# A change to a kernel

A Trainium2 kernel in raw Bass. Each change is traced through the code before it is run; then its result is given, and at the end why.

## The inputs

From the reference program:

~~~python
kernel_name = 'mk_pixart_resid_d4_seqx_r8_c10e00'
~~~

The reference program's inputs, by name, type and shape:

~~~text
x: float32 [64, 64, 128]
ctx_1024: float32 [64, 64, 128]
condB_tau: float32 [64]
fside_BxS2_0: float32 [64, 64]
condB_pt: float32 [64]
_lenS2: int32 [64]
L0_xcond_Wq: float32 [128, 128]
L0_xcond_bq: float32 [128]
L0_xcond_Wk: float32 [128, 128]
L0_xcond_bk: float32 [128]
L0_xcond_Wv: float32 [128, 128]
L0_xcond_bv: float32 [128]
L0_xcond_Wo: float32 [128, 128]
L0_xcond_bo: float32 [128]
L0_ffn_g_info: float32 [12, 2, 128]
L0_ffn_W_qkv: float32 [128, 384]
L0_ffn_W_proj: float32 [128, 128]
L0_ffn_b_proj: float32 [128]
L1_xcond_Wq: float32 [128, 128]
L1_xcond_bq: float32 [128]
L1_xcond_Wk: float32 [128, 128]
L1_xcond_bk: float32 [128]
L1_xcond_Wv: float32 [128, 128]
L1_xcond_bv: float32 [128]
L1_xcond_Wo: float32 [128, 128]
L1_xcond_bo: float32 [128]
L1_ffn_Wg: float32 [128, 8]
L1_ffn_We: float32 [128, 128]
L1_ffn_be: float32 [128]
L2_xcond_W_a: float32 [128, 128]
L2_xcond_W_c: float32 [128, 256]
L2_ffn_gate_w: float32 [128, 8]
L2_ffn_sh_gate: float32 [128, 256]
L2_ffn_sh_up: float32 [128, 256]
L2_ffn_sh_down: float32 [256, 128]
L2_ffn_rt_gate: float32 [8, 128, 256]
L2_ffn_rt_up: float32 [8, 128, 256]
L2_ffn_rt_down: float32 [8, 256, 128]
L3_xcond_Wq: float32 [128, 128]
L3_xcond_bq: float32 [128]
L3_xcond_Wk: float32 [128, 128]
L3_xcond_bk: float32 [128]
L3_xcond_Wv: float32 [128, 128]
L3_xcond_bv: float32 [128]
L3_xcond_Wo: float32 [128, 128]
L3_xcond_bo: float32 [128]
L3_ffn_Wr: float32 [8, 128]
L3_ffn_br: float32 [8]
L3_ffn_W1: float32 [8, 512, 128]
L3_ffn_b1: float32 [8, 512]
L3_ffn_W2: float32 [8, 128, 512]
L3_ffn_b2: float32 [8, 128]
~~~

## The kernel

This version passes the check below. Parts that the changes do not touch are left out, as marked.

~~~python
from contextlib import ExitStack
import numpy as np
import concourse.bass as bass
from concourse import mybir
from concourse.alu_op_type import AluOpType as ALU
ACT = mybir.ActivationFunctionType
AX = mybir.AxisListType
F32 = mybir.dt.float32
BF16 = mybir.dt.bfloat16
I32 = mybir.dt.int32
U32 = mybir.dt.uint32
STOP_AFTER = 99
B, S, D = 64, 64, 128
H, E = 16, 8
G = H // 2
TOK = B * S
TILES = TOK // 128
CHUNK = 512
CHUNKS = TOK // CHUNK
TPC = CHUNK // 128
BPC = CHUNK // S
REG = 5
EPS = 1e-5
VW = E * 2 + 1
NE = 8
CAP = TOK // NE
# ... lines 27 to 33 stand in the diff
    fold = (p[:, None] % S == np.arange(S)[None, :]).astype(np.float32)
    is_reg = (np.arange(S) < REG)[None, :]
    cst = np.concatenate([
        np.eye(128), fold, fold * np.where(is_reg, 0.5, 1.0), np.zeros((128, 64)),
        head[:, None] % 2 == np.arange(2)[None, :], pair[:, None] % 2 == np.arange(2)[None, :],
        pair[:, None] == np.arange(G)[None, :],
        p[:, None] // S == pair[None, :] % 2, p[:, None] // S == np.arange(G)[None, :] % 2,
        np.zeros((128, 112)), head[:, None] == np.arange(H)[None, :], np.zeros((128, 112)),
        head[:, None] == p[None, :] % H, (p[:, None] // H == np.arange(CHUNKS)[None, :]) / H,
        np.repeat(NE - np.arange(NE), TILES)[None, :] + 0 * p[:, None],
        np.tile(np.arange(TILES) > 0, NE)[None, :] + 0 * p[:, None],
        p[:, None] <= p[None, :],
        np.arange(S)[None, :] + 0 * p[:, None], p[:, None] % S,
# ... lines 47 to 52 stand in the diff
    if not isinstance(value, int) or value > 0:
        eng.wait_ge(semaphore, value)
def pipeline(eng, count, period, lag, step):
    first = -(-max(lag + 1, period) // period)
    for k in range(first * period):
        step(k, k // period, k % period, lambda l, k=k: k - l >= 0)
    with eng.Fori(first, count // period) as turn:
        for u in range(period):
            step(turn * period + u, turn, u, lambda l: True)
    for k in range(count, count + lag):
        step(k, k // period, k % period, lambda l, k=k: k - l < count)
def build(nc, a, out):
    ctx = ExitStack()
    with ctx:
        def sb(name, shape, dt=F32):
            return ctx.enter_context(nc.sbuf_tensor(name, shape, dt))
        def pb(name):
            return ctx.enter_context(nc.psum_tensor(name, [128, 512], F32))
        def sem(name):
# ... lines 72 to 78 stand in the diff
        cst = sb("cst", [128, CST_COLS])
        ident = cst[:, 0:128]
        fold2 = cst[:, 128:192]
        fold_self = cst[:, 192:256]
        hp_mask = cst[:, 320:322]
        g2_mask = cst[:, 322:324]
        g_mask = cst[:, 324:332]
        v_mask = cst[:, 332:460]
        v_ones = cst[:, 460:468]
        heads_pad = cst[:, 468:708]
        heads_rep = cst[:, 708:836]
        mean_h = cst[:, 836:844]
        first_w = cst[:, 844:1100]
        not_first = cst[:, 1100:1356]
        upto = cst[:, 1356:1484]
        idx_row = cst[:, 1484:1548]
        idx_col = cst[:, 1548:1549]
        half_f = cst[0:2, 1549:1677]
# ... lines 97 to 102 stand in the diff
        ext = sb("ext", [CHUNKS, 6])
        clsb = sb("clsb", [CHUNKS, 3, CHUNK], BF16)
        neg_class = sb("neg_class", [2, H * REG], BF16)
        reg_den = [sb(f"reg_den{i}", [128, 2, 4]) for i in range(2)]
        reg_out = sb("reg_out", [128, B, REG])
# ... lines 108 to 113 left out
        xn = sb("xn", [128, TPC, D])
        xts = [sb(f"xts{i}", [128, CHUNK]) for i in range(2)]
# ... lines 116 to 119 left out
        rows_sb = sb("rows_sb", [65, TOK], BF16)
        addR = rows_sb[0:3, :]
        clsrow = rows_sb[32:33, :]
        maskR = sb("maskR", [3, TOK], BF16)
# ... lines 124 to 129 left out
        mx = [sb(f"mx{i}", [128, G]) for i in range(2)]
        Pr = [sb(f"Pr{i}", [128, 512]) for i in range(2)]
        Pt = [sb(f"Pt{i}", [128, 512]) for i in range(2)]
# ... lines 133 to 139 stand in the diff
        logit = sb("logit", [128, NE, TILES])
        oh = sb("oh", [128, NE, TILES])
        rt = sb("rt", [128, 4, NE, TILES])
# ... lines 143 to 154 left out
        sc2 = [sb(f"sc2{i}", [128, CHUNK]) for i in range(2)]
# ... lines 156 to 163 left out
        dest = sb("dest", [128, TILES], U32)
        ei = sb("ei", [128, 2, NE], I32)
        ef = sb("ef", [128, 3, NE])
        slots = sb("slots", [128, SLOTS, NE])
# ... lines 168 to 174 stand in the diff
        b1r = maskR[0:3, :]
# ... lines 176 to 183 stand in the diff
        psT = pb("psT")
        psY = pb("psY")
        x_loaded = sem("x_loaded")
# ... lines 187 to 232 left out
        slot_free = sem("slot_free")
# ... lines 234 to 266 left out
        zero_ready = sem("zero_ready")
        zeroed = sem("zeroed")
        xn_kept = sem("xn_kept")
        place_step = sem("place_step")
        score_act = sem("score_act")
# ... lines 272 to 278 stand in the diff
        sh_gate = sem("sh_gate")
        sh_up = sem("sh_up")
        sh_act = sem("sh_act")
# ... lines 282 to 284 left out
        e_turned = sem("e_turned")
        e_xT = sem("e_xT")
        e_hidden = sem("e_hidden")
        e_act = sem("e_act")
        e_h = sem("e_h")
        e_hturned = sem("e_hturned")
# ... lines 291 to 297 stand in the diff
        ones_again = sem("ones_again")
        routed_added = sem("routed_added")
        PLACE_STEPS = [0, 12, 24]
# ... lines 301 to 330 left out
        MOE = [(5, 256, SLOTS, 0), (7, 512, SLOTS, SLOTS)]
# ... lines 332 to 337 left out
        def _(sp):
            sp.dma_start(ctxT[:, 0:1024], a["ctxT"][:, 0:1024]).then_inc(ctx_first, 16)
            sp.dma_start(cst[:, :], a["cst"]).then_inc(cst_loaded, 16)
# ... lines 341 to 348 left out
            sp.dma_start(be[:, :], a["L1_ffn_be"].broadcast_to([128, D])).then_inc(w1f_loaded, 16)
# ... lines 350 to 352 left out
            for h in range(2):
                sp.dma_start(gcols[64 * h:64 * h + 64, 0, :], a["pt2"][h:h + 1, :].broadcast_to([64, TILES])).then_inc(l2_loaded, 16)
            sp.dma_start(rw[:, 0, :], a["L2_ffn_gate_w"]).then_inc(mw_loaded, 16)
# ... lines 356 to 363 stand in the diff
                sp.dma_start(addR[j:j + 1, :].rearrange("o (b k) -> o b k", b=B), dlb[:, j, :]).then_inc(rows_moved, 16)
            sp.wait_ge(rows_moved, 48)
            sp.dma_start(dl[:, 1, :], a["L3_ffn_b1"]).then_inc(b_loaded, 16)
# ... lines 367 to 372 left out
            if STOP_AFTER >= 5:
                sp.wait_ge(win_step, 7)
                sp.wait_ge(win_filled, 1)
                for j in range(2):
# ... lines 377 to 383 stand in the diff
                if m == 0:
                    sp.wait_ge(pv_ready, units_before[3])
                    w_in = wv[:, 0:(NE + 1) * 512]
# ... lines 387 to 408 left out
                                     a["L3_ffn_W2T"][e].rearrange("e (j p) d -> p e j d", p=128)).then_inc(experts_loaded, 16)
                sp.wait_ge(scattered, 16 * TILES * (m + 1))
# ... lines 411 to 423 stand in the diff
                mixture(1)
            final_x = min(STOP_AFTER, 8)
# ... lines 426 to 434 left out
        def _(pool):
            for i in range(2):
                pool.memset(on[i][:, :, :], 0.0).then_inc(consts_ready, 1)
# ... lines 438 to 444 stand in the diff
                             v_ones.unsqueeze(1).broadcast_to([128, B, G])).then_inc(consts_ready, 1)
            def attention(l):
                wb = units_before[l]
                def step(k, turn, u, live):
# ... lines 449 to 451 left out
                    pool.sem_inc(slot_free, 1)
                    pool.tensor_tensor(
                        kbd[s][:, :].rearrange("p (g k) -> p g k", g=G),
                        KT[:, bass.ds(at, S)].unsqueeze(1).broadcast_to([128, G, S]),
                        g_mask[:, :].unsqueeze(2).broadcast_to([128, G, S]), ALU.mult).then_inc(staged, 1)
                    pool.tensor_tensor(
                        qbd[s][:, :].rearrange("p (g k) -> p g k", g=2),
                        QT[:, bass.ds(at, S)].unsqueeze(1).broadcast_to([128, 2, S]),
                        hp_mask[:, :].unsqueeze(2).broadcast_to([128, 2, S]), ALU.mult).then_inc(staged, 1)
# ... lines 461 to 469 left out
                pipeline(pool, B, 4, 0, step)
# ... lines 471 to 475 left out
            def classes():
# ... lines 477 to 479 left out
                pool.memset(by_batch(clsb[:, 1, :])[:, :, 0:REG], 0.0).then_inc(sim_pool, 1)
                pool.wait_ge(sim_step, 6)
                pool.partition_all_reduce(ext[:, 2:4], ext[:, 0:2], CHUNKS, bass.bass_isa.ReduceOp.max).then_inc(sim_pool, 2)
            def registers():
                def step(k, turn, u, live):
                    s, r = u, (u + 1) % 2
                    if live(0):
                        wait_reuse(pool, reg_scores, k - 1)
                        pool.sem_inc(slot_free, 1)
                        pool.tensor_tensor(
                            kbd[s][:, 0:4 * H * REG].rearrange("p (b h q) -> p b h q", b=4, h=H),
                            QT[:, bass.ds(k * 4 * S, 4 * S)].rearrange("p (b s) -> p b s", b=4)[:, :, 0:REG]
                            .unsqueeze(2).broadcast_to([128, 4, H, REG]),
                            heads_pad[:, 112:128].unsqueeze(1).unsqueeze(3).broadcast_to([128, 4, H, REG]),
                            ALU.mult).then_inc(reg_staged, 1)
                    if live(1):
                        wait_reuse(pool, reg_turned, k - 2)
                        pool.wait_ge(reg_rden, k)
                        pool.sem_inc(slot_free, 1)
                        pool.tensor_tensor(
                            th[r][0:H * REG, :].rearrange("p (b j s) -> p b j s", b=4, j=2),
                            Pr[r][0:H * REG, 0:4 * S].rearrange("p (b s) -> p b s", b=4).unsqueeze(2)
                            .broadcast_to([H * REG, 4, 2, S]),
                            reg_den[r][0:H * REG, 1, :].unsqueeze(2).unsqueeze(3).broadcast_to([H * REG, 4, 2, S]),
                            ALU.mult).then_inc(reg_probs, 1)
                pool.wait_ge(sim_step, 10)
                pipeline(pool, REG_STEPS, 2, 1, step)
# ... lines 507 to 516 left out
            if STOP_AFTER >= 5:
                pool.wait_ge(scores_ready, units_before[2])
                pool.memset(maskR[0:2, :], -4.0 * BIG).then_inc(win_filled, 1)
# ... lines 520 to 526 stand in the diff
                    pool.wait_ge(xt_ready, CHUNKS * 4 + k + 1)
                    pool.sem_inc(slot_free, 1)
                    pool.tensor_copy(xt2[u], xts[u][:, :]).then_inc(x2_copied, 1)
                pipeline(pool, CHUNKS, 2, 0, keep_xt)
            def mixture(m):
                ln, F, tiles, before = MOE[m]
                if m == 0:
                    pool.wait_ge(cx_in_psum, CHUNKS)
# ... lines 535 to 560 stand in the diff
                pool.wait_ge(e_hidden, MOE[0][2])
                pool.wait_ge(e_out, MOE[0][2])
                pool.tensor_copy(VB[:, :, :].rearrange("p b (g w) -> p b g w", w=VW)[:, :, :, VW - 1],
                                 v_ones.unsqueeze(1).broadcast_to([128, B, G])).then_inc(ones_again, 1)
# ... lines 565 to 568 left out
        def _(v):
# ... lines 570 to 645 left out
            def prepare(l, ln, tau):
                def step(k, turn, u, live):
                    s = u % 2
                    if live(0):
                        v.wait_ge(xt_in_psum, CHUNKS * ln + k + 1)
                        v.tensor_copy(xts[s][:, :], (psT, psY)[s][:, :]).then_inc(xt_ready, 1)
# ... lines 652 to 667 left out
            def attention(l):
# ... lines 669 to 671 left out
                def step(k, turn, u, live):
                    if masked and live(0):
                        wait_reuse(v, scores_ready, wb + k - 1)
                        v.tensor_copy(addL[u % 2][0:1, :].rearrange("o (j s) -> o j s", j=2),
                                      clsrow[:, bass.ds(k * S, S)]
                                      .unsqueeze(1).broadcast_to([1, 2, S])).then_inc(class_staged, 1)
# ... lines 678 to 688 left out
                    if u % 2 == 0 and live(4):
# ... lines 690 to 695 left out
                        v.reciprocal(rden[:, :].unsqueeze(2), oo[:, :, VW - 1:VW]).then_inc(rden_ready, 1)
# ... lines 697 to 704 left out
                    if u % 2 == 1 and live(7):
# ... lines 706 to 709 left out
                        v.tensor_tensor(xt, psY[:, 0:128], xt, ALU.add).then_inc(x_updated, 1)
# ... lines 711 to 713 left out
            def classes():
# ... lines 715 to 719 left out
                v.tensor_copy(n2g[:, :], psY[:, 0:1]).then_inc(sim_step, 1)
# ... lines 721 to 746 left out
                for j, c in ((0, 0.0), (2, 1.0)):
                    v.memset(by_batch(clsb[:, j, :])[:, :, 0:REG], c).then_inc(sim_step, 1)
            def registers():
                rows = slice(0, H * REG)
                def step(k, turn, u, live):
                    s, r = u, (u + 1) % 2
                    if live(0):
# ... lines 754 to 756 left out
                        v.tensor_reduce(mx[s][rows, 0:4], sc, AX.X, ALU.max).then_inc(reg_max, 1)
# ... lines 758 to 762 left out
                    if live(1):
# ... lines 764 to 768 left out
                        v.reciprocal(reg_den[r][rows, 1, :], reg_den[r][rows, 0, :]).then_inc(reg_rden, 1)
                    if live(3):
                        v.wait_ge(reg_pv, k - 2)
                        wait_reuse(v, reg_folded, k - 4)
                        v.tensor_tensor(sc2[r][rows, :].rearrange("p (b c) -> p b c", b=4),
                                        psO[r][rows, :].rearrange("p (b c) -> p b c", b=4),
                                        own_head.unsqueeze(1).broadcast_to([H * REG, 4, 128]), ALU.mult).then_inc(reg_masked, 1)
                    if live(4):
                        v.wait_ge(reg_folded, k - 3)
                        v.tensor_copy(reg_out[:, bass.ds((k - 4) * 4, 4), :].rearrange("p b q -> p (b q)"),
                                      (psT, psY)[s][:, 0:4 * REG]).then_inc(reg_kept, 1)
# ... lines 780 to 805 left out
            def xt_evac(ln, k, u):
                v.wait_ge(xt_in_psum, CHUNKS * ln + k + 1)
                v.tensor_copy(xts[u][:, :], (psT, psY)[u][:, :]).then_inc(xt_ready, 1)
# ... lines 809 to 838 left out
            def mixture1():
                norms(3)
                def step(k, turn, u, live):
                    if live(0):
                        xt_evac(3, k, u)
                    if live(1):
# ... lines 845 to 848 left out
                        v.tensor_tensor(Yt[:, bass.ds((k - 1) * CHUNK, CHUNK)].rearrange("p (t d) -> p t d", d=D),
                                        psS[r][:, :].rearrange("p (t d) -> p t d", d=D),
                                        be[:, :].unsqueeze(1).broadcast_to([128, TPC, D]), ALU.add).then_inc(y_kept, 1)
# ... lines 852 to 864 left out
                def update(k, turn, u, live):
                    if live(0):
                        v.wait_ge(y_gated, TPC * (k + 1))
                        xc = X[:, bass.ds(k * TPC, TPC), :].rearrange("p t d -> p (t d)")
                        v.tensor_tensor(xc, Yt[:, bass.ds(k * CHUNK, CHUNK)], xc, ALU.add).then_inc(x_updated, TPC)
# ... lines 870 to 873 left out
            def attention2():
                norms(4)
                def step(k, turn, u, live):
                    s, r = u, (u + 1) % 2
                    if live(4):
                        v.wait_ge(th_ready, k - 3)
                        xc = X[:, bass.ds((k - 4) * TPC, TPC), :].rearrange("p t d -> p (t d)")
                        v.tensor_tensor(xc, th[s][:, :], xc, ALU.add).then_inc(x_updated, TPC)
# ... lines 882 to 884 left out
                    if live(0):
# ... lines 886 to 889 left out
                        v.tensor_copy(KT[:, bass.ds(k * CHUNK, CHUNK)], psP[0][:, :]).then_inc(a_ready, 1)
                    if live(2):
# ... lines 892 to 896 left out
                        v.tensor_tensor(cx[s][:, :].rearrange("p (t d) -> p t d", d=D),
                                        psO[0][:, :].rearrange("p (t d) -> p t d", d=D),
                                        den[s][:, 1, :].unsqueeze(2).broadcast_to([128, TPC, D]), ALU.mult).then_inc(cx_ready, 1)
# ... lines 900 to 904 left out
                pipeline(v, CHUNKS, 2, 5, step)
            if STOP_AFTER >= 4:
                mixture1()
            def mixture(m):
                ln, F, tiles, before = MOE[m]
                norms(ln)
                v.wait_ge(mw_loaded, 48)
                def step(k, turn, u, live):
# ... lines 913 to 916 left out
                    if live(1):
                        r = (u + 1) % 2
                        if m == 0:
                            v.wait_ge(xt_ready, CHUNKS * ln + k)
                            v.tensor_copy(KT[:, bass.ds((k - 1) * CHUNK, CHUNK)], xts[r][:, :]).then_inc(xT_kept, 1)
# ... lines 922 to 926 left out
                        else:
                            v.tensor_tensor(dst, src, rb[:, :].unsqueeze(2).broadcast_to([128, NE, TPC]), ALU.add).then_inc(logit_ready, 1)
                pipeline(v, CHUNKS, 2, 1, step)
# ... lines 930 to 943 left out
                done(v.tensor_tensor(slots[:, :, :], slot_no.unsqueeze(2).broadcast_to([128, SLOTS, NE]),
                                     ef[:, 1, :].unsqueeze(1).broadcast_to([128, SLOTS, NE]), ALU.is_ge))
# ... lines 946 to 948 left out
                done(v.scalar_tensor_tensor(rt[:, 0, :, :], ef[:, 2, :].unsqueeze(2).broadcast_to([128, NE, TILES]), 128.0,
# ... lines 950 to 956 left out
                done(v.tensor_copy(dest[:, :], gate[:, 2, :]))
# ... lines 958 to 968 left out
                        v.tensor_tensor(xc, psO[(u + 1) % 2][:, :], xc, ALU.add).then_inc(sh_added, 1)
                if m == 0:
# ... lines 971 to 976 stand in the diff
                        v.tensor_copy(xT[s], (psT, psY)[s][:, 0:128]).then_inc(e_xT, 1)
                    if live(1):
                        r = (s + 1) % 2
                        if m == 0:
                            v.wait_ge(e_act, before + k)
                            wait_reuse(v, e_hturned, before + k - 2)
                            v.tensor_tensor(hb[r][:, 0:F], act2[r][:, 0:F], psS[r][:, F:2 * F], ALU.mult).then_inc(e_h, 1)
                    if live(2):
                        v.wait_ge(e_hturned, before + k - 1)
                        wait_reuse(v, e_out, before + k - 3)
                        v.tensor_copy(hT[s][:, 0:F], psP[s][:, 0:F]).then_inc(e_hT, 1)
                pipeline(v, tiles, 8, 2, expert_step)
                if m == 0:
# ... lines 990 to 996 stand in the diff
                        v.tensor_tensor(xc, QT[:, bass.ds(k * CHUNK, CHUNK)], xc, ALU.add).then_inc(x_updated, TPC)
                    if m == 0 and live(1):
                        for t in range(TPC):
                            tile_stats(6, (k - 1) * TPC + t)
                pipeline(v, CHUNKS, 2, 1, update)
# ... lines 1002 to 1015 left out
        def _(act):
            act.dma_start(W[0][:, :, :], a["W"][0].rearrange("j d e -> d j e")).then_inc(w0_loaded, 16)
            act.dma_start(bqkv[:, :, :].rearrange("p l j -> p (l j)"), a["bqkv"]).then_inc(w0_loaded, 16)
            act.dma_start(tau_b[:, :], a["condB_tau"].rearrange("(o b) -> o b", o=1).broadcast_to([128, B])).then_inc(side_loaded, 16)
            act.dma_start(gcol[:, 0:1], a["g_first"]).then_inc(g_loaded, 16)
            act.dma_start(dl[:, 0, :], a["fside_BxS2_0"]).then_inc(side_loaded, 16)
            act.dma_start(bo[:, :, :].rearrange("p l d -> p (l d)"), a["bo"].broadcast_to([128, 4 * D])).then_inc(w_loaded, 16)
# ... lines 1023 to 1030 left out
            def normalise(ln, k):
                wait_reuse(act, xt_in_psum, CHUNKS * ln + k)
                for j in range(TPC):
                    t = k * TPC + j
                    act.activation(xn[:, j, :], X[:, bass.ds(t, 1), :].rearrange("p o d -> p (o d)"),
                                   ACT.Identity, bias=nmr[:, bass.ds(t, 1)],
                                   scale=rstd[:, bass.ds(t, 1)]).then_inc(xn_ready, 1)
            def double(l, c, src, slot):
                wait_reuse(act, v_proj, 2 * (CHUNKS * l + c - 1))
                act.activation(xd[slot][:, :, :, :], src.rearrange("p (b s) -> p b s", b=BPC).unsqueeze(2)
                               .broadcast_to([128, BPC, 2, S]), ACT.Copy).then_inc(doubled, 1)
            def take_keys(l, c, slot):
                act.wait_ge(k_proj, CHUNKS * l + c + 1)
                act.activation(KT[:, bass.ds(c * CHUNK, CHUNK)], psP[slot][:, :], ACT.Identity,
                               bias=bqkv[:, l, 1:2]).then_inc(k_ready, 1)
            def keys(l):
                def step(k, turn, u, live):
                    if live(0):
                        if l == 0:
                            act.wait_ge(ctx_first if isinstance(k, int) and k < 2 else ctx_loaded,
                                        16 if isinstance(k, int) and k < 2 else 48)
                        double(l, k, ctxT[:, bass.ds(k * CHUNK, CHUNK)], u)
                    if live(1):
                        take_keys(l, k - 1, (u + 1) % 2)
                pipeline(act, CHUNKS, 2, 1, step)
            def prepare(l, ln, cross):
                def step(k, turn, u, live):
                    if live(0):
                        normalise(ln, k)
                    if live(1) and not cross:
                        r = (u + 1) % 2
                        act.wait_ge(xt_ready, CHUNKS * ln + k)
                        double(l, k - 1, xts[r][:, :], r)
                        take_keys(l, k - 1, r)
                pipeline(act, CHUNKS, 2, 1, step)
            def attention(l):
                wb = units_before[l]
                def step(k, turn, u, live):
# ... lines 1069 to 1077 left out
                    if u % 2 == 1 and live(5):
# ... lines 1079 to 1082 left out
                        act.activation(ots[o][:, :], psT[:, 0:128], ACT.Copy).then_inc(ot_evac, 1)
                pipeline(act, B, 4, 5, step)
            def classes():
                act.wait_ge(q_ready, 2 * CHUNKS)
                for c in range(CHUNKS):
                    wait_reuse(act, sq_summed, c - 1)
                    act.activation(sq[c % 2][:, :], QT[:, CHUNK * c:CHUNK * c + CHUNK], ACT.Square).then_inc(squared, 1)
# ... lines 1090 to 1093 left out
            def registers():
                rows = slice(0, H * REG)
                def step(k, turn, u, live):
                    s = u
                    if live(0):
                        act.wait_ge(reg_shifted, k + 1)
                        act.activation(Pr[s][rows, 0:4 * S], Pr[s][rows, 0:4 * S], ACT.Exp).then_inc(reg_exp, 1)
                    if live(2):
                        act.wait_ge(reg_turned, k - 1)
                        wait_reuse(act, reg_pv, k - 3)
                        act.activation(Pt[s][:, 0:4 * H * REG], psP[s][:, 0:4 * H * REG], ACT.Copy).then_inc(reg_evac, 1)
# ... lines 1105 to 1125 left out
            def mixture1():
# ... lines 1127 to 1129 left out
                pipeline(act, CHUNKS, 2, 0, step)
# ... lines 1131 to 1138 left out
                pipeline(act, CHUNKS, 2, 0, gated)
            def attention2():
                rstds(4)
                def step(k, turn, u, live):
# ... lines 1143 to 1153 left out
                    if live(3):
                        act.wait_ge(c_in_psum, k - 2)
                        wait_reuse(act, x_updated, TILES * 4 + TPC * (k - 4))
                        act.activation(th[r][:, :], psS[1][:, :], ACT.Tanh).then_inc(th_ready, 1)
# ... lines 1158 to 1164 left out
                pipeline(act, CHUNKS, 2, 3, step)
            if STOP_AFTER >= 4:
                mixture1()
            def mixture(m):
                ln, F, tiles, before = MOE[m]
                rstds(ln)
                def step(k, turn, u, live):
                    wait_reuse(act, xn_kept, CHUNKS * m + k)
                    normalise(ln, k)
                pipeline(act, CHUNKS, 2, 0, step)
                if m == 0:
# ... lines 1176 to 1182 left out
                    pipeline(act, CHUNKS, 2, 0, shared_step)
                def expert_step(k, turn, u, live):
                    s = u % 2
                    if live(1):
                        r = (s + 1) % 2
                        act.wait_ge(e_hidden, before + k)
                        if m == 0:
                            wait_reuse(act, e_h, before + k - 2)
                            act.activation(act2[r][:, 0:F], psS[r][:, 0:F], ACT.Silu).then_inc(e_act, 1)
                        else:
                            wait_reuse(act, e_hturned, before + k - 2)
                            act.activation(hb[r][:, 0:F], psS[r][:, 0:F], ACT.Relu).then_inc(e_h, 1)
                    if live(3):
# ... lines 1196 to 1202 stand in the diff
                    act.wait_ge(sh_out, CHUNKS)
                pipeline(act, tiles, 8, 3, expert_step)
            if STOP_AFTER >= 5:
# ... lines 1206 to 1216 left out
        def _(pe):
# ... lines 1218 to 1230 left out
            def keys(l):
                def step(k, turn, u, live):
                    pe.wait_ge(doubled, CHUNKS * l + k + 1)
                    project_kv(l, k, ctxT[:, bass.ds(k * CHUNK, CHUNK)], u)
                pipeline(pe, CHUNKS, 2, 0, step)
            def prepare(l, ln, cross):
                w = W[l]
                def step(k, turn, u, live):
                    s = u % 2
                    if live(0):
                        pe.wait_ge(xn_ready, TPC * (CHUNKS * ln + k + 1))
                        wait_reuse(pe, xt_ready, CHUNKS * ln + k - 1)
                        for j in range(TPC):
                            mm = pe.transpose((psT, psY)[s][:, 128 * j:128 * j + 128], xn[:, j, :], ident)
                        mm.then_inc(xt_in_psum, 1)
                    if live(1):
# ... lines 1247 to 1250 left out
                        pe.matmul(psS[r][:, :], w[:, 0, :], xts[r][:, :], start=True, stop=True).then_inc(q_proj, 1)
                        if not cross:
                            project_kv(l, c, xts[r][:, :], r)
                pipeline(pe, CHUNKS, 2, 1, step)
            def attention(l, add):
# ... lines 1256 to 1259 left out
                def step(k, turn, u, live):
                    s = u % 2
                    if live(0):
# ... lines 1263 to 1267 left out
                        rows, left = (2, addL[s]) if masked else (3, onesr)
                        row = add[0:rows, bass.ds(k * S, S)]
                        pe.matmul(psS[s][:, :].rearrange("p (g k) -> p g k", g=G), left[:, :],
                                  row.unsqueeze(1).broadcast_to([rows, G, S]),
                                  start=False, stop=True).then_inc(scores_ready, 1)
                    if live(1):
# ... lines 1274 to 1276 left out
                        for g in range(4):
                            mm = pe.transpose(psP[r][:, 128 * g:128 * g + 128], Pr[r][:, 128 * g:128 * g + 128], ident)
                        mm.then_inc(p_turned, 1)
                    if live(2):
                        r = s
                        pe.wait_ge(p_evac, wb + k - 1)
                        us = (u + 2) % 4
# ... lines 1284 to 1342 left out
            def attention2():
# ... lines 1344 to 1347 left out
                def step(k, turn, u, live):
# ... lines 1349 to 1361 left out
                    if live(0):
                        turn_x(4, k, u)
                        wait_reuse(pe, a_ready, k)
                        pe.matmul(psP[0][:, :], wa[:, 0, :], ctxT[:, bass.ds(k * CHUNK, CHUNK)], start=True, stop=True).then_inc(a_in_psum, 1)
# ... lines 1366 to 1374 left out
                    if live(2):
                        pe.wait_ge(at_ready, k - 1)
                        wait_reuse(pe, cx_ready, k - 2)
                        for j in range(TPC):
                            mm = pe.matmul(psO[0][:, 128 * j:128 * j + 128], at2[s][:, 128 * j:128 * j + 128],
                                           QT[:, bass.ds((k - 2) * CHUNK + 128 * j, 128)], start=True, stop=True)
                        mm.then_inc(cx_in_psum, 1)
                    if live(1):
# ... lines 1383 to 1385 left out
                        pe.matmul(psS[0][:, :], half[:, :], maskR[0:2, bass.ds((k - 1) * CHUNK, CHUNK)], start=True, stop=False)
                        for j in range(TPC):
                            mm = pe.matmul(psS[0][:, 128 * j:128 * j + 128], xts[r][:, 128 * j:128 * j + 128],
                                           KT[:, bass.ds((k - 1) * CHUNK + 128 * j, 128)], start=False, stop=(j == TPC - 1))
                        mm.then_inc(s2_ready, 1)
                pipeline(pe, CHUNKS, 2, 3, step)
            def mixture(m):
                ln, F, tiles, before = MOE[m]
                pe.wait_ge(mw_loaded, 48)
                def step(k, turn, u, live):
                    if live(0):
                        turn_x(ln, k, u)
                    if live(1):
# ... lines 1399 to 1401 left out
                        for j in range(TPC):
                            mm = pe.matmul(psO[r][:, NE * j:NE * j + NE], xts[r][:, 128 * j:128 * j + 128], rw[:, m, :],
                                           start=True, stop=True)
                        mm.then_inc(route_pe, 1)
                pipeline(pe, CHUNKS, 2, 1, step)
                ranks(m + 1)
                pe.wait_ge(experts_loaded, 16 * (6 if m == 0 else 10))
                def shared_step(k, turn, u, live):
                    if live(0):
                        for j in range(2):
                            for half, ps, made, free, n in ((0, psS, sh_gate, sh_act, 2 * k + j - 1), (1, psP, sh_up, sh_hid, 2 * k + j - 1)):
                                wait_reuse(pe, free, n)
                                at = NE * 512 + 256 * half + 128 * j
                                pe.matmul(ps[j][:, :], wv[:, at:at + 128], KT[:, bass.ds(k * CHUNK, CHUNK)],
# ... lines 1416 to 1426 left out
                if m == 0:
                    pe.wait_ge(xT_kept, CHUNKS)
                    pe.wait_ge(route_step, ROUTE_STEPS * 2)
                    pipeline(pe, CHUNKS, 2, 1, shared_step)
# ... lines 1431 to 1437 left out
                def expert_step(k, turn, u, live):
                    nonlocal next_e
                    s = u % 2
                    if live(0):
                        if u % 4 == 0:
                            pe.wait_ge(tiles_loaded[u // 4], 16 * (tiles // 8) * m + 16 * (turn + 1))
                        wait_reuse(pe, e_xT, before + k - 1)
                        pe.transpose((psT, psY)[s][:, 0:128], xl[u // 4][:, 128 * (u % 4):128 * (u % 4) + 128],
                                     ident).then_inc(e_turned, 1)
                    if live(1):
                        r = (s + 1) % 2
                        e_in = expert_of(k - 1) if u == 0 or next_e is None else next_e
                        pe.wait_ge(e_xT, before + k)
                        wait_reuse(pe, e_h, before + k - 2)
# ... lines 1452 to 1458 left out
                    if live(2):
                        pe.wait_ge(e_h, before + k - 1)
                        wait_reuse(pe, e_hT, before + k - 3)
                        for j in range(F // 128):
                            mm = pe.transpose(psP[s][:, 128 * j:128 * j + 128], hb[s][:, 128 * j:128 * j + 128], ident)
                        mm.then_inc(e_hturned, 1)
                    if live(3):
                        r = (s + 1) % 2
                        pe.wait_ge(e_hT, before + k - 2)
                        wait_reuse(pe, e_y, before + k - 4)
# ... lines 1469 to 1475 left out
                pipeline(pe, tiles, 8, 3, expert_step)
            def classes():
                pe.wait_ge(sim_step, 2)
                pe.wait_ge(k_ready, 2 * CHUNKS)
                pe.matmul(psY[:, 0:1], heads_rep, gcol[:, 1:2], start=True, stop=True).then_inc(sim_pe, 1)
                pe.wait_ge(q_ready, 2 * CHUNKS)
                for c in range(CHUNKS):
                    mm = pe.matmul(psS[1][:, :], guide_pad[:, 112 - H * c:240 - H * c], QT[:, CHUNK * c:CHUNK * c + CHUNK],
# ... lines 1484 to 1490 left out
                pe.sem_inc(sim_pe, 1)
# ... lines 1492 to 1495 left out
            def registers():
                rows, cols = slice(0, H * REG), H * REG
                pe.wait_ge(v_ready, 2 * CHUNKS * 2)
                def step(k, turn, u, live):
                    s, r = u, (u + 1) % 2
                    if live(0):
                        pe.wait_ge(reg_staged, k + 1)
                        wait_reuse(pe, reg_shifted, k - 1)
                        pe.matmul(psS[s][rows, 0:4 * S], neg_class[:, :], maskR[0:2, bass.ds(k * 4 * S, 4 * S)],
                                  start=True, stop=False)
                        for b in range(4):
                            mm = pe.matmul(psS[s][rows, S * b:S * b + S], kbd[s][:, cols * b:cols * b + cols],
                                           KT[:, bass.ds(k * 4 * S + S * b, S)], start=False, stop=(b == 3))
                        mm.then_inc(reg_scores, 1)
                    if live(2):
                        pe.wait_ge(reg_probs, k - 1)
                        wait_reuse(pe, reg_evac, k - 3)
                        for b in range(4):
                            mm = pe.transpose(psP[s][:, cols * b:cols * b + cols], th[s][rows, 128 * b:128 * b + 128],
                                              ident[rows, 0:cols])
                        mm.then_inc(reg_turned, 1)
                    if live(3):
                        pe.wait_ge(reg_evac, k - 2)
                        wait_reuse(pe, reg_masked, k - 4)
                        for b in range(4):
                            vb = VB[:, bass.ds((k - 3) * 4 + b, 1), :].rearrange("p o (g w) -> p (o g) w", w=VW)
                            mm = pe.matmul(psO[r][rows, 128 * b:128 * b + 128], Pt[r][:, cols * b:cols * b + cols],
# ... lines 1523 to 1561 left out
            if STOP_AFTER >= 7:
                pe.wait_ge(e_y, SLOTS)
                pe.wait_ge(e_hT, SLOTS)
# ... lines 1565 to 1610 left out
~~~

## The check

Each version is built for the chip and then run in the instruction-level simulator with its race detector on. The run must end, and the outputs must be finite and agree with the reference within bounds. A version can fail by a data race, a semaphore race, a deadlock, NaN or inf, wrong values, a read of memory that it has not written, or a refusal by the build. The simulator fills memory that was never written with NaN and refuses most reads of bytes that still belong to an earlier tile.

## Change 1, to the kernel above

~~~diff
--- before.py
+++ after.py
@@ -27,7 +27,7 @@
 WINDOW, DEV_POW = 16.0, 128.0
 BIG = float(2 ** 60)
 SLOTS = -(-(TOK // 128 + 8 - 1) // 4) * 4
-CST_COLS = 332 + 128 + G + 240 + 128 + 8 + 256 + 256 + 128 + 64 + 1 + 128 + SLOTS + 128 + REG
+CST_COLS = 332 + 128 + G + 240 + 128 + 8 + 256 + 256 + 128 + 64 + 1 + 128 + SLOTS + 128 + REG + TILES + 1
 def constants():
     p = np.arange(128)
     head, pair = p // E, p // (2 * E)
@@ -47,6 +47,7 @@
         p[None, :] // S == p[:, None],
         np.arange(SLOTS)[None, :] + 0 * p[:, None],
         p[:, None] // REG == head[None, :], 0.5 * (p[:, None] % REG == np.arange(REG)[None, :]),
+        128 * np.arange(1, TILES + 1)[None, :] + p[:, None], p[:, None],
     ], axis=1).astype(np.float32)
     return cst
 def wait_reuse(eng, semaphore, value):
@@ -72,7 +73,8 @@
             return ctx.enter_context(nc.semaphore(name))
         X = sb("X", [128, TILES, D])
         ctxT = sb("ctxT", [128, TOK])
-        QT = sb("QT", [128, TOK])
+        QT = sb("QT", [128, TILES * (D + 1)])
+        rows_of_x = QT[:, :].rearrange("p (t d) -> p t d", d=D + 1)
         KT = sb("KT", [128, TOK])
         VB = sb("VB", [128, B, G * VW])
         xd = [sb(f"xd{i}", [128, BPC, 2, S]) for i in range(2)]
@@ -97,6 +99,8 @@
         slot_no = cst[:, 1677:1677 + SLOTS]
         own_head = cst[0:H * REG, 1677 + SLOTS:1805 + SLOTS]
         fold_reg = cst[0:H * REG, 1805 + SLOTS:1805 + SLOTS + REG]
+        row_no = cst[:, 1805 + SLOTS + REG:1805 + SLOTS + REG + TILES]
+        lane = cst[:, 1805 + SLOTS + REG + TILES:]
         gcol = sb("gcol", [128, 2])
         guide_pad = sb("guide_pad", [128, 240])
         n2g = sb("n2g", [128, 1])
@@ -133,7 +137,8 @@
         rden = sb("rden", [128, 2 * G])
         on = [sb(f"on{i}", [128, 2, H * E]) for i in range(2)]
         ots = [sb(f"ots{i}", [128, 128]) for i in range(2)]
-        th = [sb(f"th{i}", [128, CHUNK]) for i in range(2)]
+        xl = [sb(f"xl{i}", [128, TPC * (D + 1)]) for i in range(2)]
+        th = [xl[i][:, 0:CHUNK] for i in range(2)]
         n2 = [kbd[0], kbd[1], Pt[0], Pt[1], Pr[0]]
         sq = [Pr[1], th[1]]
         simr = th[0][0:CHUNKS, :]
@@ -168,7 +173,9 @@
         slotf = sb("slotf", [128, SLOTS])
         slot_e = sb("slot_e", [128, SLOTS], I32)
         wv = VB[:, :, :].rearrange("p b c -> p (b c)")
-        xl, ys = th, xts
+        ys = xts
+        by_row = lambda x: x[:, :].rearrange("p (t d) -> p t d", d=D + 1)
+        to_row = [sb(f"to_row{i}", [128, TPC], U32) for i in range(2)]
         xT = [Pr[i][:, 0:128] for i in range(2)]
         sh_h = [kbd, Pt]
         hb, hT, act2 = kbd, Pt, sc2
@@ -176,8 +183,8 @@
         b2r = sb("b2r", [3, NE * D], BF16)
         b2l = sb("b2l", [64, 3, 16])
         b2b = sb("b2b", [64, 3, 16], BF16)
-        xs_dram = nc.dram_tensor("xs_dram", [SLOTS * 128, D], F32).ap()
-        ys_dram = nc.dram_tensor("ys_dram", [SLOTS * 128, D], F32).ap()
+        xs_dram = [nc.dram_tensor(f"xs_dram{m}", [SLOTS * 128, D + 1], F32).ap() for m in range(2)]
+        ys_dram = nc.dram_tensor("ys_dram", [TOK + 128, D], F32).ap()
         psS = [pb("psS0"), pb("psS1")]
         psP = [pb("psP0"), pb("psP1")]
         psO = [pb("psO0"), pb("psO1")]
@@ -272,7 +279,10 @@
         scattered = sem("scattered")
         experts_loaded = sem("experts_loaded")
         tiles_loaded = [sem(f"tiles_loaded{i}") for i in range(2)]
-        tiles_stored = [sem(f"tiles_stored{i}") for i in range(2)]
+        rows_out = [sem(f"rows_out{i}") for i in range(2)]
+        rows_back = [sem(f"rows_back{i}") for i in range(4)]
+        numbered = sem("numbered")
+        row_nos = sem("row_nos")
         scored = sem("scored")
         rows_scaled = sem("rows_scaled")
         xT_kept = sem("xT_kept")
@@ -291,7 +301,6 @@
         e_hT = sem("e_hT")
         e_out = sem("e_out")
         e_y = sem("e_y")
-        gathered = sem("gathered")
         b_split = sem("b_split")
         b_rows = sem("b_rows")
         b_loaded = sem("b_loaded")
@@ -356,8 +365,9 @@
             sp.dma_start(rw[:, 1, :], a["L3_ffn_WrT"]).then_inc(mw_loaded, 16)
             sp.dma_start(rb[:, :], a["L3_ffn_br"].broadcast_to([128, NE])).then_inc(mw_loaded, 16)
             sp.wait_ge(zero_ready, 1)
-            sp.dma_start(xs_dram.rearrange("(t p) d -> p t d", p=128),
-                         th[0][:, 0:128].unsqueeze(1).broadcast_to([128, SLOTS, 128])).then_inc(zeroed, 16)
+            for m in range(2):
+                sp.dma_start(xs_dram[m].rearrange("(t p) d -> p t d", p=128),
+                             xl[0][:, 0:D + 1].unsqueeze(1).broadcast_to([128, SLOTS, D + 1])).then_inc(zeroed, 16)
             wmaskb_by_tile = [wmaskb[32 * j:32 * j + 32, :] for j in range(2)]
             sp.wait_ge(delta_split, 5)
             for j in range(3):
@@ -377,7 +387,7 @@
                     sp.dma_start(maskR[j:j + 1, :].rearrange("o (t j k) -> o t j k", j=2, k=S)[:, :, j, :],
                                  wmaskb_by_tile[j]).then_inc(win_rows, 16)
                 sp.wait_ge(staged, 2 * units_before[3])
-                sp.dma_start(QT[:, :].rearrange("p (t d) -> p t d", d=D),
+                sp.dma_start(QT[:, 0:TOK].rearrange("p (t d) -> p t d", d=D),
                              a["ctx_1024"].rearrange("b s d -> (b s) d").rearrange("(t p) d -> p t d", p=128)).then_inc(ctx2_loaded, 16)
             def mixture(m):
                 ln, F, tiles, before = MOE[m]
@@ -411,13 +421,15 @@
                 def groups(dram, k):
                     return dram[bass.ds(k * 512, 512), :].rearrange("(t p) d -> p t d", p=128)
                 def step(k, turn, u, live):
-                    if live(0):
-                        wait_reuse(sp, e_turned, (before + 4 * k - 4) if not isinstance(k, int) or k > 1 else 0)
-                        sp.dma_start(xl[u][:, :].rearrange("p (t d) -> p t d", d=D), groups(xs_dram, k)).then_inc(tiles_loaded[u], 16)
-                    if live(2):
-                        sp.wait_ge(e_y, before + 4 * k - 4)
-                        sp.dma_start(groups(ys_dram, k - 2), ys[u][:, :].rearrange("p (t d) -> p t d", d=D)).then_inc(tiles_stored[u], 16)
-                pipeline(sp, tiles // 4, 2, 2, step)
+                    wait_reuse(sp, e_xT, (before + 4 * k - 4) if not isinstance(k, int) or k > 1 else 0)
+                    sp.dma_start(by_row(xl[u]), groups(xs_dram[m], k)).then_inc(tiles_loaded[u], 16)
+                pipeline(sp, tiles // 4, 2, 0, step)
+                for i in range(2):
+                    sp.wait_ge(rows_out[i], 16 * (tiles // 2) * (m + 1))
+                ys_rows = ys_dram[128:, :].rearrange("(t p) d -> p t d", p=128)
+                for q in range(4):
+                    sp.dma_start(QT[:, 0:TOK].rearrange("p (t d) -> p t d", d=D)[:, 8 * q:8 * q + 8, :],
+                                 ys_rows[:, 8 * q:8 * q + 8, :]).then_inc(rows_back[q], 16)
             if STOP_AFTER >= 6:
                 mixture(0)
             if STOP_AFTER >= 8:
@@ -438,7 +450,7 @@
             pool.memset(onesr[:, :], 1.0).then_inc(consts_ready, 1)
             pool.memset(ones_row[:, :], 1.0).then_inc(consts_ready, 1)
             pool.memset(ones128[:, :], 1.0).then_inc(consts_ready, 1)
-            pool.memset(th[0][:, 0:128], 0.0).then_inc(zero_ready, 1)
+            pool.memset(xl[0][:, 0:D + 1], 0.0).then_inc(zero_ready, 1)
             pool.wait_ge(cst_loaded, CST_DMAS * 16)
             pool.tensor_copy(half[:, :], half_f).then_inc(half_ready, 1)
             pool.tensor_copy(VB[:, :, :].rearrange("p b (g w) -> p b g w", w=VW)[:, :, :, VW - 1],
@@ -520,7 +532,7 @@
             if STOP_AFTER >= 5:
                 pool.wait_ge(ctx2_loaded, 16)
                 pool.wait_ge(gauss_ready, 1)
-                rows = QT[:, :].rearrange("p (t d) -> p t d", d=D)
+                rows = QT[:, 0:TOK].rearrange("p (t d) -> p t d", d=D)
                 pool.tensor_tensor(rows, rows, gcols[:, 1, :].unsqueeze(2).broadcast_to([128, TILES, D]), ALU.mult).then_inc(gauss_ready, 1)
                 def keep_xt(k, turn, u, live):
                     wait_reuse(pool, c_in_psum, k - 1)
@@ -535,26 +547,29 @@
                 def step(k, turn, u, live):
                     pool.wait_ge(xn_ready, TPC * (CHUNKS * ln + k + 1))
                     pool.sem_inc(slot_free, 1)
-                    pool.tensor_copy(QT[:, bass.ds(k * CHUNK, CHUNK)], xn[:, :, :].rearrange("p t d -> p (t d)")).then_inc(xn_kept, 1)
+                    pool.tensor_copy(QT[:, bass.ds(k * TPC * (D + 1), TPC * (D + 1))].rearrange("p (t d) -> p t d", d=D + 1)[:, :, 0:D],
+                                     xn[:, :, :]).then_inc(xn_kept, 1)
                 pipeline(pool, CHUNKS, 2, 0, step)
+                pool.tensor_copy(rows_of_x[:, :, D], row_no).then_inc(numbered, 1)
+                pool.wait_ge(numbered, m + 1)
                 pool.wait_ge(xn_kept, CHUNKS * (m + 1))
-                pool.wait_ge(zeroed, 16)
+                pool.wait_ge(zeroed, 32)
                 if m == 0:
                     pool.wait_ge(scored, 2)
-                    rows = QT[:, :].rearrange("p (t d) -> p t d", d=D)
+                    rows = rows_of_x[:, :, 0:D]
                     pool.tensor_tensor(rows, rows, gate[:, 3, :].unsqueeze(2).broadcast_to([128, TILES, D]),
                                        ALU.mult).then_inc(rows_scaled, 1)
                     pool.wait_ge(rows_scaled, 1)
                 pool.wait_ge(place_step, PLACE_STEPS[m + 1])
                 for t in range(TILES):
-                    pool.indirect_dma_start(xs_dram[:, :], bass.IndirectOffsetOnAxis(dest[:, t:t + 1], 0),
-                                            QT[:, D * t:D * t + D], None).then_inc(scattered, 16)
-                for i in range(2):
-                    pool.wait_ge(tiles_stored[i], 16 * (tiles // 8) * (m + 1))
-                pool.wait_ge(scattered, 16 * TILES * (m + 1))
-                for t in range(TILES):
-                    pool.indirect_dma_start(QT[:, D * t:D * t + D], None, ys_dram[:, :],
-                                            bass.IndirectOffsetOnAxis(dest[:, t:t + 1], 0)).then_inc(gathered, 16)
+                    pool.indirect_dma_start(xs_dram[m][:, :], bass.IndirectOffsetOnAxis(dest[:, t:t + 1], 0),
+                                            rows_of_x[:, t, :], None).then_inc(scattered, 16)
+                def put_back(k, turn, u, live):
+                    pool.wait_ge(e_y, before + k + 1)
+                    pool.sem_inc(slot_free, 1)
+                    pool.indirect_dma_start(ys_dram[:, :], bass.IndirectOffsetOnAxis(to_row[u // 4][:, u % 4:u % 4 + 1], 0),
+                                            ys[u // 4][:, 128 * (u % 4):128 * (u % 4) + 128], None).then_inc(rows_out[u // 4], 16)
+                pipeline(pool, tiles, 8, 0, put_back)
             if STOP_AFTER >= 6:
                 mixture(0)
             if STOP_AFTER >= 7:
@@ -971,6 +986,10 @@
                     pipeline(v, CHUNKS, 2, 1, shared_step)
                 def expert_step(k, turn, u, live):
                     s = u % 2
+                    if u % 4 == 0 and live(0):
+                        v.wait_ge(e_turned, before + k + 1)
+                        wait_reuse(v, rows_out[u // 4], 64 * (tiles // 8) * m + 64 * turn)
+                        v.tensor_scalar(to_row[u // 4][:, :], by_row(xl[u // 4])[:, :, D], lane, None, ALU.max).then_inc(row_nos, 1)
                     if live(0):
                         v.wait_ge(e_turned, before + k + 1)
                         wait_reuse(v, e_hidden, before + k - 1)
@@ -990,7 +1009,8 @@
                     v.wait_ge(sh_added, CHUNKS)
                     if STOP_AFTER >= 7:
                         keys(3)
-                v.wait_ge(gathered, 16 * TILES * (m + 1))
+                for q in range(4):
+                    v.wait_ge(rows_back[q], 16 * (m + 1))
                 def update(k, turn, u, live):
                     if live(0):
                         xc = X[:, bass.ds(k * TPC, TPC), :].rearrange("p t d -> p (t d)")
@@ -1196,7 +1216,7 @@
                         act.wait_ge(e_out, before + k - 2)
                         us = (u + 5) % 8
                         if us % 4 == 0:
-                            wait_reuse(act, tiles_stored[us // 4], 16 * (tiles // 8) * m + 16 * (turn - (1 if u < 3 else 0)))
+                            wait_reuse(act, rows_out[us // 4], 64 * (tiles // 8) * m + 64 * (turn - (1 if u < 3 else 0)))
                         act.activation(ys[us // 4][:, 128 * (us % 4):128 * (us % 4) + 128], psO[(s + 1) % 2][:, 0:128],
                                        ACT.Copy).then_inc(e_y, 1)
                 if m == 0:
~~~

### Trace

1. The hunks in order, with TOK=4096, TILES=32, TPC=4, CHUNKS=8, SLOTS=40, D=128.
 - `CST_COLS` gains TILES+1; `constants()` gains two column groups.
 - `QT` grows from 4096 to 32*129=4128 columns; `rows_of_x` is a view of pitch 129.
 - `row_no` and `lane` are slices of `cst`.
 - `xl` becomes its own pair [128, 516]; `th` becomes `xl[i][:, 0:512]`.
 - `ys = xts`, `by_row` has pitch 129, and `to_row` is a pair of U32 [128,4].
 - `xs_dram` becomes one buffer per m with 129 columns; `ys_dram` has TOK+128 rows.
 - Semaphores: `tiles_stored` and `gathered` go; `rows_out`, `rows_back`, `numbered` and `row_nos` come.
 - SP: zeroing becomes two DMAs, the ctx load goes to `QT[:, 0:TOK]`, and tile loads are gated by `e_xT`. Stores become four linear reads back into QT.
 - Pool: wider memset, `QT[:, 0:TOK]`, copies at pitch 129, `numbered`, `zeroed` 32, 129-wide scatters, `put_back`.
 - Vector: `to_row` is computed, and `rows_back` is waited on. Activation: the `ys` reuse wait now uses `rows_out`.

2. Constants. The old sum is 332+128+8+240+128+8+256+256+128+64+1+128+40+128+5=1850, and 1805+SLOTS+REG=1850. `row_no` is 1850:1882 and `lane` is 1882:1883, the last column. `128 * np.arange(1, TILES + 1)[None, :] + p[:, None]` is [128,32] and `p[:, None]` is [128,1], so both fit. `row_no[p,t]`=128+token. The added space is about 324 bytes per partition; the total cannot be formed.

3. Zeroing. `xl[0][:, 0:D + 1]` is memset over 129 columns before `zero_ready`, and both DMAs read exactly those columns. The printed consumer waits `pool.wait_ge(zeroed, 32)`, both DMAs in full. `th[0]` shares these bytes and is first rewritten in the similarity or register stages. Whatever orders that write after the DMAs stands in left-out lines. If such a line waits for 16 it no longer covers two DMAs; nothing printed decides it.

4. Scatter rows. Pool copies xn chunk k into QT from 516k at pitch 129, columns 0:D. For k=0 that is 0..515 and for k=7 it is 3612..4127, within 4128. `pool.tensor_copy(rows_of_x[:, :, D], row_no)` fills column 128 of every row, and `numbered` is waited to m+1. The gate multiply touches `[:, :, 0:D]` only, so row numbers stay whole. The scatter sends `rows_of_x[:, t, :]`, 129 values, into rows of 129. Padding rows keep 0 from the zeroing, since each m has its own buffer.

5. Load into `xl`. `sp.dma_start(by_row(xl[u]), groups(xs_dram[m], k))` puts tile j of the group at columns 129j..129j+128. Tile 0 occupies 0..127 with its number at 128; tile 1 data is at 129..256 with its number at 257; tile 2 data starts at 258; tile 3 data is at 387..514 with its number at 515.
 Reuse: k=2 waits `e_xT` >= 4, so tiles 0..3 have been copied. The last, k=9, waits 32. For m=1, k=2 waits 44. Vector reads the row numbers before its `xT` copy of the same group, so that gate covers the read too.

6. Who reads `xl` after this load? Vector reads `by_row(xl[u // 4])[:, :, D]`, columns 128, 257, 386, 515, which matches. The other reader is TensorE in `expert_step`: `pe.transpose((psT, psY)[s][:, 0:128], xl[u // 4][:, 128 * (u % 4):128 * (u % 4) + 128], ...)`. This line is printed in the kernel and no hunk alters it.
 By hand: u=0 reads 0..127, right. u=1 reads 128..255: the row number of tile 0's row, then features 0..126 of tile 1. u=2 reads 256..383: feature 127 of tile 1, tile 1's row number, then features 0..125 of tile 2. u=3 reads 384..511: features 126 and 127 of tile 2, tile 2's number, then features 0..124 of tile 3.
 All those columns are loaded, so there is no NaN and no out-of-bounds access. The operand is a legal [128,128] fp32 slice. Could the name `xl` still be a pitch-128 view? No: `xl = [sb(f"xl{i}", [128, TPC * (D + 1)]) ...]`, and the old alias line is now `ys = xts`.
 Three tiles of every four therefore feed shifted features to the experts, with a value between 128 and 4223 in one feature wherever the row before is real.

7. Does anything hide the shift? The expert hidden product is formed from this `xT`, and `ys` goes to the row given by the correctly read number. So wrong expert results are added into X for about three quarters of the tokens, at m=0 and again at m=1. Silu, Relu and products of thousands by weights stay finite in fp32.

8. `to_row`. `v.tensor_scalar(..., lane, None, ALU.max)` has fp32 input and an fp32 pointer scalar; 4223 is exact. A real row gives 128+token and a padding row gives its own partition number, so indices are unique inside one scatter, as the Trainium skill's DMA page requires for indirect scatters. Nobody waits on `row_nos`, but Pool waits `e_y` for that tile, whose chain passes through the later Vector `e_xT` increment. VectorE is strict FIFO by the skill's TensorE page, so the write precedes it.

9. Reuse counts. `rows_out[i]` gains 16 per tile, 64 per turn, 320 per mixture. Vector waits 320m+64*turn: turn 0 of m=0 is skipped, turn 2 waits 128, the last turn (4) waits 256, and m=1 begins at 320. Activation at u=3 or 7 has us=0 or 4 and waits the same value. The next turn's scatters cannot start before those waits, so a mixed count cannot meet them. At Vector k=8 the wait on slot 0 needs `e_y` of tiles 0..3, whose `e_hT` was made by Vector at k=2..5; no cycle forms.

10. Return path. SP waits `rows_out[i]` for 320(m+1) on both slots, then reads `ys_dram[128:, :]` in four parts into `QT[:, 0:TOK]`. The scatters out of QT finished earlier by `scattered` 512(m+1). Vector waits each `rows_back[q]` for 16(m+1). `update` reads QT at pitch 128, which agrees with this load. Every token row is written if each has one expert slot.

11. Weighing. Ordering and counts of the new DMA path close on the printed lines; the early guard on `th[0]` stays unseen. The certain fault on every schedule is step 6: the load uses pitch 129 while the PE transpose still indexes by 128. The forecast is a run that ends with finite outputs far from the reference.

Verdict before the run: it gives wrong values (chance of passing: 4 in 100).

### Result

The version failed with a data race.

~~~text
RaceCondition: Single-core race (core 0)
WRITE(ys_dram) without proper synchronization with prior op WRITE(ys_dram) that updates rows_out0 to 80, but this WRITE only waited on rows_out0 >= 64. Both are SDMA packets (numbered per (queue, engine) ring, over the whole run, in the order their producers registered them): prior is packet #40 on SWDGE queue 0 (qPoolDynamic) engine 8; current is packet #45 on SWDGE queue 0 (qPoolDynamic) engine 8: same ring (engine 8), but no packet from #40 up to (not including) #45 carries DMB or WB, and a bit on the later packet itself orders nothing before it. Remedy: DMB or WB on the earlier packet (or  [cut]
Prior Instruction I-855 :  PL DMACopy out=[dt.float32@ys_dram_set:[[128, 4224], [1, 128]]] in=[dt.float32@xts0_set:[[512, 128], [1, 128]], dt.uint32@to_row0_set:[[4, 128], [1, 1]], R[Pool_last_index_853]] queue=qPoolDynamic mode=Copy oob_is_err=True cce_op=AluOpType.bypass single_packet=False ant_dge_precooked=False  update:S[rows_out0]+=16
Current Instruction I-890 :  PL DMACopy out=[dt.float32@ys_dram_set:[[128, 4224], [1, 128]]] in=[dt.float32@xts1_set+128:[[512, 128], [1, 128]], dt.uint32@to_row1_set+1:[[4, 128], [1, 1]], R[Pool_last_index_888]] queue=qPoolDynamic mode=Copy oob_is_err=True cce_op=AluOpType.bypass single_packet=False ant_dge_precooked=False  update:S[rows_out1]+=16
~~~

## Trying a fix

`I-855` reads `xts0` and `to_row0` at column 0 and raises `rows_out0` to 80, so it is `put_back` of k=8. `I-890` reads `xts1` and `to_row1+1`, so it is k=13. Its ordering reaches only `rows_out0` >= 64, Activation's wait for tiles 0..3; the remedy text is cut. The change's `ALU.max` with `lane` sends every padding row on partition p to row p of `ys_dram`, so two part-filled tiles, here likely 8 and 13, write the same rows unordered. Step 8 checked uniqueness only inside one scatter. The waits retire a tile before the one eight later, so eight padding blocks suffice, indexed by the static `u`; serialising the scatters is unneeded. Apart from this race, step 6's pitch slip in `pe.transpose` also needs mending.

~~~diff
--- before.py
+++ after.py
@@ -28,5 +28,5 @@
 BIG = float(2 ** 60)
 SLOTS = -(-(TOK // 128 + 8 - 1) // 4) * 4
-CST_COLS = 332 + 128 + G + 240 + 128 + 8 + 256 + 256 + 128 + 64 + 1 + 128 + SLOTS + 128 + REG + TILES + 1
+CST_COLS = 332 + 128 + G + 240 + 128 + 8 + 256 + 256 + 128 + 64 + 1 + 128 + SLOTS + 128 + REG + TILES + 8
 def constants():
     p = np.arange(128)
@@ -48,5 +48,5 @@
         np.arange(SLOTS)[None, :] + 0 * p[:, None],
         p[:, None] // REG == head[None, :], 0.5 * (p[:, None] % REG == np.arange(REG)[None, :]),
-        128 * np.arange(1, TILES + 1)[None, :] + p[:, None], p[:, None],
+        128 * np.arange(8, TILES + 8)[None, :] + p[:, None], 128 * np.arange(8)[None, :] + p[:, None],
     ], axis=1).astype(np.float32)
     return cst
@@ -185,5 +185,5 @@
         b2b = sb("b2b", [64, 3, 16], BF16)
         xs_dram = [nc.dram_tensor(f"xs_dram{m}", [SLOTS * 128, D + 1], F32).ap() for m in range(2)]
-        ys_dram = nc.dram_tensor("ys_dram", [TOK + 128, D], F32).ap()
+        ys_dram = nc.dram_tensor("ys_dram", [TOK + 8 * 128, D], F32).ap()
         psS = [pb("psS0"), pb("psS1")]
         psP = [pb("psP0"), pb("psP1")]
@@ -427,5 +427,5 @@
                 for i in range(2):
                     sp.wait_ge(rows_out[i], 16 * (tiles // 2) * (m + 1))
-                ys_rows = ys_dram[128:, :].rearrange("(t p) d -> p t d", p=128)
+                ys_rows = ys_dram[8 * 128:, :].rearrange("(t p) d -> p t d", p=128)
                 for q in range(4):
                     sp.dma_start(QT[:, 0:TOK].rearrange("p (t d) -> p t d", d=D)[:, 8 * q:8 * q + 8, :],
@@ -990,5 +990,6 @@
                         v.wait_ge(e_turned, before + k + 1)
                         wait_reuse(v, rows_out[u // 4], 64 * (tiles // 8) * m + 64 * turn)
-                        v.tensor_scalar(to_row[u // 4][:, :], by_row(xl[u // 4])[:, :, D], lane, None, ALU.max).then_inc(row_nos, 1)
+                        v.tensor_tensor(to_row[u // 4][:, :], by_row(xl[u // 4])[:, :, D],
+                                        lane[:, TPC * (u // 4):TPC * (u // 4) + TPC], ALU.max).then_inc(row_nos, 1)
                     if live(0):
                         v.wait_ge(e_turned, before + k + 1)
@@ -1463,5 +1464,5 @@
                             pe.wait_ge(tiles_loaded[u // 4], 16 * (tiles // 8) * m + 16 * (turn + 1))
                         wait_reuse(pe, e_xT, before + k - 1)
-                        pe.transpose((psT, psY)[s][:, 0:128], xl[u // 4][:, 128 * (u % 4):128 * (u % 4) + 128],
+                        pe.transpose((psT, psY)[s][:, 0:128], xl[u // 4][:, (D + 1) * (u % 4):(D + 1) * (u % 4) + D],
                                      ident).then_inc(e_turned, 1)
                     if live(1):
~~~

Padding rows take 0..1023 by u and partition; token rows take 1024..5119, within 5120. Tiles that share a block are eight apart, and the `rows_out` wait of the same slot retires the earlier one; at m=1 that wait begins at 320. The transpose now skips the number column. `lane` adds 28 bytes per partition. Remaining risks are that space total, `tensor_tensor` writing U32 from fp32, and left-out lines that use the buffers. Chance of passing: 84 in 100.

The patched version passed the check.

The run confirms the patched version as a whole under the simulator; it was not run on a chip. The patch cures the race: unordered scatters no longer share a row, and no wait was added. It gives up no overlap, only 7 more `cst` columns and 896 more rows of `ys_dram`. The pitch mend of `pe.transpose` follows from the code, but no run tested it alone. That tiles 8 and 13 are part-filled stays likely.

## Why change 1 failed

For this checker, two writes to one address need an order, even where both put down dummy data. By the Trainium skill's page "DMA: Bandwidth & Descriptors", when a later descriptor on the same engine and queue completes, an earlier one is guaranteed to have finished reading, but not writing. Before the change, the linear stores of `ys_dram` within one mixture used disjoint groups of rows.

On a chip this collision is harmless by the code: both writes land in rows 0 to 127, while `ys_rows = ys_dram[128:, :]` skips them. The checker alone objects.

The pitch fault has its own rule: every reader of a buffer must use the pitch with which it was loaded. Before the change, load and transpose both used 128.

The trace in hindsight. Step 8 tested that "indices are unique inside one scatter", but not uniqueness between scatters in flight. It had already stated that a padding row gives "its own partition number"; since `lane` has no tile index, and `put_back` waits only on `e_y`, the repeated destination was visible. Step 9 counted `rows_out` for reuse of `ys` and `to_row`, and never asked what orders two writes of `ys_dram`. Step 11's "Ordering and counts of the new DMA path close" was therefore false, and so was its forecast of a run that ends with finite outputs: the race stopped the run.

Step 8's other claim, that the `to_row` write precedes Pool's read through a later Vector increment, is not contradicted: the message does not report a race on `to_row`, and the patched version keeps that chain and passes. Nothing printed waits on `row_nos` in either version.

The pitch fault of step 6 is real in the code, though its wrong values were never seen in a run: the race came first. The patched version steps the transpose by `(D + 1)` per tile.

To carry over. When linear stores become indirect scatters with dummy destinations for padding, check that rows differ across all scatters that nothing orders, not only within one. Rows nobody reads still count as a write-write race for this checker.
